# A change to a kernel

A Trainium2 kernel in Tile. Each change is traced through the code before it is run; then its result is given, and at the end why.

## The inputs

The reference program's inputs, by name, type and shape:

~~~text
L0_attn_x: float32 [8, 256, 128]
L0_attn_Wq: float32 [1024, 128]
L0_attn_Wk: float32 [1024, 128]
L0_attn_Wv: float32 [2048, 128]
L0_attn_Wb: float32 [16, 128]
L0_attn_Wa: float32 [16, 128]
L0_attn_A_log: float32 [16]
L0_attn_dt_bias: float32 [16]
L0_attn_Wo: float32 [128, 2048]
L0_attn_conv_q: float32 [1024, 4]
L0_attn_conv_k: float32 [1024, 4]
L0_attn_conv_v: float32 [2048, 4]
L0_ffn_weight: float32 [128, 128]
L1_attn_wq: float32 [128, 128]
L1_attn_wk: float32 [32, 128]
L1_attn_wv: float32 [32, 128]
L1_attn_wo: float32 [128, 128]
L1_ffn_Wr: float32 [8, 128]
L1_ffn_Wg: float32 [8, 512, 128]
L1_ffn_Wu: float32 [8, 512, 128]
L1_ffn_Wd: float32 [8, 128, 512]
~~~

## The kernel

This version passes the check below. Parts that the changes do not touch are left out, as marked.

~~~python
from contextlib import ExitStack
from typing import NamedTuple
import numpy as np
import concourse.bass as bass
import concourse.tile as tile
from concourse import mybir
from concourse._compat import with_exitstack
F32 = mybir.dt.float32
I32 = mybir.dt.int32
AF = mybir.ActivationFunctionType
ALU = mybir.AluOpType
AX = mybir.AxisListType
PSUM = bass.MemoryType.PSUM
DRAM = bass.MemoryType.DRAM
P = 128
B, T, D = 8, 256, 128
NT = B * T // P
H, DK, DV, KW = 16, 64, 128, 4
C = 64
NC = T // C
NPR = H // 2
HP = NPR // 2
NH = NPR // HP
S32 = 32
NKV, GS, HD = 4, 4, 8
E, DFF = 8, 512
NF = DFF // P
TS = T // P
LISTS = (8, 8)
XS = 8
# ... lines 31 to 37 left out
    same = row // C == col // C
# ... lines 39 to 76 left out
class Unit(NamedTuple):
    engine: str
    us: float
    needs: tuple = ()
    take: tuple = ()
    give: tuple = ()
    sets: tuple = ()
    late: float = 0.12
def merge(streams, slots):
    slots = {tag: [0.0] * n for tag, n in slots.items()}
    free, happened = {}, {}
    heads = [[0.0, next(s), s] for s in streams]
    while heads:
        able = []
        for k, (t, u, _) in enumerate(heads):
            short = any(len(slots[x]) < u.take.count(x) for x in u.take)
            if not short and all(e in happened for e in u.needs):
                ready = [happened[e] for e in u.needs] + [min(slots[x]) for x in u.take]
                able.append((max([t, free.get(u.engine, 0.0)] + ready), k))
        first = min(able)[0]
        at, k = min((x for x in able if x[0] <= first + SLACK), key=lambda x: x[1])
        u, stream = heads[k][1:]
        free[u.engine] = at + u.us
        done = at + u.us + u.late
        for x in u.take:
            slots[x].remove(min(slots[x]))
        for x in u.give:
            slots[x].append(done)
        for e in u.sets:
            happened[e] = done
        following = next(stream, None)
        if following is None:
# ... lines 109 to 115 stand in the diff
    mm = nc.tensor.matmul
    cp = ctx.enter_context(tc.tile_pool(name="const", bufs=1))
    x_in = a["x"].rearrange("(n p) d -> p n d", p=P)
    x_out = out.rearrange("(n p) d -> p n d", p=P)
    dram = ctx.enter_context(tc.tile_pool(name="dram", bufs=1, space=DRAM))
    x1 = dram.tile([P, NT, D], F32, name="x1")
    xTd = dram.tile([P, NT * P], F32, name="xTd")
    cst = cp.tile([P, N_CONST, P], F32, name="cst")
    nc.scalar.dma_start(cst, a["cst"])
    wab = cp.tile([P, 2, 2 * NPR], F32, name="wab")
    nc.scalar.dma_start(wab, a["wab"].rearrange("d p g i -> d p (g i)"))
    gate = cp.tile([P, 2, NPR], F32, name="gate")
    for j, name in enumerate(("A_log", "dt_bias")):
        for par in range(2):
            nc.scalar.dma_start(gate[C * par : C * par + C, j, :], a[name][par].partition_broadcast(C))
# ... lines 131 to 135 left out
    le64 = const(C_LE64)[:, :C]
# ... lines 137 to 142 left out
    def over_cols(v, n=P):
        return v.unsqueeze(2).to_broadcast([P, v.shape[1], n])
# ... lines 145 to 157 left out
    wp = gx.enter_context(tc.tile_pool(name="g_w", bufs=1))
# ... lines 159 to 164 left out
    pend = wp.tile(shape, F32, name="pend")
    wo = wp.tile([P, H, D], F32, name="wo")
    with tc.tile_pool(name="g_ln", bufs=2) as lp, tc.tile_pool(name="g_lp", bufs=4, space=PSUM) as pp:
        x = lp.tile([P, NT, D], F32, name="x", bufs=1)
        xT = lp.tile([P, NT * P], F32, name="xT", bufs=1)
# ... lines 170 to 172 left out
        for q in range(4):
            cols = slice(512 * q, 512 * (q + 1))
            xn = lp.tile([P, 4, D], F32, tag="ln_xn", name=f"xna{q}")
            layernorm(x[:, 4 * q : 4 * q + 4, :], xn, lp, f"a{q}")
            ps = pp.tile([P, 4, P], F32, tag="ps", name=f"lnpsa{q}")
# ... lines 178 to 181 left out
        ps = pp.tile([P, NBC, 2 * NPR], F32, tag="ps", name="gateps")
        for t in range(NBC):
            for par in range(2):
                rows = slice(C * par, C * par + C)
                mm(ps[rows, t, :], xT[:, t * C : (t + 1) * C], wab[:, par, :], start=True, stop=True)
        z = lp.tile(shape, F32, tag="rla", name="gate_z")
        e = lp.tile(shape, F32, tag="dm", name="gate_e")
        u = lp.tile(shape, F32, tag="rla", name="gate_u")
        r = lp.tile(shape, F32, tag="dm", name="gate_r")
# ... lines 191 to 198 left out
        nc.vector.scalar_tensor_tensor(e, z, -1.0, z, ALU.mult, ALU.min)
        nc.scalar.activation(e, e, AF.Exp)
        nc.scalar.activation(negA, gate[:, 0, :], AF.Exp)
        nc.vector.tensor_scalar(negA, negA, -1.0, None, ALU.mult)
        nc.vector.tensor_scalar(u, e, 1.0, None, ALU.add)
        nc.vector.scalar_tensor_tensor(e, u, -1.0, e, ALU.add, ALU.subtract)
        nc.vector.reciprocal(r, u)
        nc.vector.tensor_tensor(e, e, r, ALU.mult)
        nc.scalar.activation(u, u, AF.Ln)
        nc.vector.tensor_tensor(u, u, e, ALU.subtract)
        nc.vector.scalar_tensor_tensor(u, z, 0.0, u, ALU.max, ALU.add)
        nc.vector.tensor_tensor(la, u, over_chunks(negA), ALU.mult)
        for lhsT, dst, name in ((le, pin, "pin"), (gt, dec, "dec"), (cross, pend, "pend")):
            ps = pp.tile(shape, F32, tag="ps", name=f"{name}ps")
            mm(ps, lhsT, la, start=True, stop=True)
            nc.scalar.activation(dst, ps, AF.Exp)
    with (
        gx,
        tc.tile_pool(name="g_s", bufs=2) as sp,
        tc.tile_pool(name="g_b", bufs=2) as bp,
# ... lines 219 to 227 stand in the diff
            nc.gpsimd.memset(m, 0.0)
        def rsqrt(dst, src, tag):
            t = bp.tile(list(src.shape), F32, tag="rsq", name=f"rsq{tag}")
            bits = dst.bitcast(I32)
            nc.vector.tensor_scalar(bits, src.bitcast(I32), 1, None, ALU.logical_shift_right)
            nc.vector.tensor_scalar(bits, bits, -1.0, float(0x5F3759DF), ALU.mult, ALU.add)
            for _ in range(3):
                nc.vector.tensor_tensor(t, dst, dst, ALU.mult)
                nc.vector.scalar_tensor_tensor(t, t, -0.5, src, ALU.mult, ALU.mult)
                nc.vector.scalar_tensor_tensor(dst, t, 1.5, dst, ALU.add, ALU.mult)
# ... lines 238 to 243 left out
            )
        def rows(h):
            return slice(C * h, C * h + C)
        def chan(h):
            return rows(1 - h)
        def quad(h, k):
            return slice(C * h + S32 * k, C * h + S32 * k + S32)
# ... lines 251 to 258 stand in the diff
        small = [P, NC, NPR]
        def loads():
            for b, q in enumerate(seqs):
                yield Unit("SP", 0.5, take=("xT",), sets=(("xT", b),), late=2.5)
                q.xT = bp.tile([P, T], F32, tag="xT", name=f"xT{b}")
                nc.sync.dma_start(q.xT, xTd[:, b * T : (b + 1) * T])
        def weights(v):
            kind = "wv" if v else "w"
# ... lines 267 to 273 stand in the diff
            yield Unit("PE", 0.95, needs=needs + (("xT", b),), take=("pa", ytag) + take, give=(wtag,) + give, sets=sets, late=0.35)
            xT = seqs[b].xT
            ps = pa.tile([P, 2, T], F32, tag="pa", name=f"proj{y[1:]}")
            y = sp.tile([P, 2, T], F32, tag=ytag, name=y, bufs=4 if ytag == "y" else 2)
            for j in range(2):
                mm(ps[:, j, :], w()[:, j, :], xT, start=True, stop=True)
# ... lines 280 to 282 left out
            for j, i in enumerate((i0, i1)):
                yield Unit("DVE", 1.17, give=("pa",) if j else ())
                for s in range(1, KW):
                    nc.vector.scalar_tensor_tensor(
                        y[:, j, s:], ps[:, j, : T - s], conv[:, i, KW - 1 - s : KW - s], y[:, j, s:], ALU.mult, ALU.add
                    )
            yield Unit("ACT", 0.53, give=() if ytag == "y" else (ytag,), sets=(("silu", y.name),))
# ... lines 290 to 295 left out
            return y
        def channels(jobs):
            while jobs:
                b, n, i = jobs.pop(0)
                q = seqs[b]
                k = HP * n + i
# ... lines 302 to 308 stand in the diff
                )
                yield Unit("ACT", 0.53, sets=(("sq", b, k),))
                nc.scalar.activation(y, q.kq[n][:, i], AF.Square)
                q.sq[k] = y
        def norms():
            for b, q in enumerate(seqs):
                for n in range(NH):
                    yield Unit(
                        "PE",
                        0.3,
                        needs=tuple(("sq", b, HP * n + i) for i in range(HP)),
                        take=("pb",),
                        give=("y",) * HP,
                        late=1.0,
                    )
                    ps = pb.tile([P, 2 * T], F32, tag="ps", name=f"nr{b}_{n}")
                    for i in range(HP):
                        sums = q.sq[HP * n + i].rearrange("p s t -> p (s t)")
                        mm(ps[S32 * i : S32 * i + S32, :], heads, sums, start=True, stop=True)
                    yield Unit("ACT", 0.47, give=("pb",))
                    nr = sp.tile([P, 2, T], F32, tag="nr", name=f"nr{b}_{n}", bufs=1)
                    nc.scalar.copy(nr.rearrange("p s t -> p (s t)"), ps)
                    yield Unit("PE", 1.0, take=("pb",), late=0.3)
                    nps = pb.tile([P, 2, NC, HP], F32, tag="ps", name=f"nps{b}_{n}")
                    for s in range(2):
                        for c in range(NC):
                            for h in range(2):
                                cols = slice(c * C, (c + 1) * C)
                                mm(nps[rows(h), s, c, :], nr[:, s, cols], pick[:, h, :], start=True, stop=True)
                    yield Unit("DVE", 0.1, give=("pb",))
                    if n == 0:
                        q.nrm = bp.tile([P, 2, NC, NPR], F32, tag="nrm", name=f"nrm{b}")
                    nc.vector.tensor_scalar(
                        q.nrm[:, :, :, n * HP : (n + 1) * HP], nps, 1e-12, None, ALU.max
                    )
                yield Unit("DVE", 2.5, sets=(("rn", b),))
                bc = slice(b * NC, (b + 1) * NC)
                r2 = bp.tile(small, F32, tag="r2", name=f"r2{b}")
                q.rn = bp.tile(small, F32, tag="rn", name=f"rn{b}")
                rsqrt(q.rn, q.nrm[:, 0], f"k{b}")
                nc.vector.tensor_tensor(r2, q.rn, q.rn, ALU.mult)
                q.nbr = bp.tile(small, F32, tag="nbr", name=f"nbr{b}")
                nc.vector.scalar_tensor_tensor(q.nbr, beta[:, bc], -1.0, r2, ALU.mult, ALU.mult)
                q.nbp = bp.tile(small, F32, tag="nbp", name=f"nbp{b}")
                nc.vector.tensor_tensor(q.nbp, q.nbr, pin[:, bc], ALU.mult)
                yield Unit("POOL", 0.2, sets=(("nbh", b),))
                q.nbh = bp.tile([P, NH, NC, HP], F32, tag="nbh", name=f"nbh{b}")
                nc.gpsimd.tensor_copy(
                    q.nbh.rearrange("p n c i -> p c n i"), q.nbr.rearrange("p c (n i) -> p c n i", i=HP)
                )
        def values(jobs):
            while jobs:
                b, i = jobs.pop(0)
                q = seqs[b]
                n = i // HP
                tile_ = {}
                def dst():
# ... lines 366 to 372 stand in the diff
                    2 * NPR + 2 * i,
                    2 * NPR + 2 * i + 1,
                    dst,
                    f"yv{b}_{i}",
                    (("rn", b), ("wv", b, i)) + (() if first else (("vt", b, n),)),
                    take,
                    "yv",
                    "wv",
                    ("xT",) if i == NPR - 1 else (),
                    (("vt", b, n),) if first else (),
                )
                yield Unit("PE", 0.42, take=("pb",), late=0.3)
# ... lines 385 to 394 stand in the diff
                    tag = f"{b}_{c}"
                    yield Unit("POOL", 1.0, take=("rla",))
                    rla = gp.tile([P, NPR, C], F32, tag="rla", name=f"rla{tag}", bufs=1)
                    nc.gpsimd.tensor_tensor(
                        rla,
                        le64.unsqueeze(1).to_broadcast([P, NPR, C]),
                        over_cols(la[:, b * NC + c, :], C),
                        ALU.mult,
                    )
                    yield Unit("PE", 1.08, take=("pb", "dm"), give=() if c else ("rla",), late=0.2)
                    ps = pb.tile([P, NPR, C], F32, tag="ps", name=f"G{tag}")
                    mm(ps, gt, rla, start=True, stop=True)
                    if c > 0:
                        yield Unit("PE", 1.06, take=("pb", "pbs"), give=("rla",), late=0.2)
                        ps2 = pb.tile([P, NPR, C], F32, tag="ps", name=f"pb{tag}")
                        mm(ps2, cross, rla, start=True, stop=True)
                    yield Unit("ACT", 1.2, give=("pb",))
                    q.dm[c] = gp.tile([P, NPR, C], F32, tag="dm", name=f"dm{tag}")
                    nc.scalar.activation(q.dm[c], ps, AF.Exp)
                    if c > 0:
# ... lines 415 to 444 stand in the diff
                    for n in range(NH):
                        give = ("pbs",) if n == NH - 1 else ()
                        yield Unit(
                            "POOL", 0.69, needs=(("kk", b, c, n), ("pbs", b, c)), give=give, sets=(("qs", b, c, n),)
                        )
                        cols = slice(c * C, (c + 1) * C)
                        x = q.kq[n][:, :, 1, cols]
                        nc.gpsimd.tensor_tensor(x, x, q.pbs[c][:, n * HP : (n + 1) * HP], ALU.mult)
        def inverses():
            for b, q in enumerate(seqs):
                yield Unit("PE", 0.22, needs=(("nbh", b),), take=("pb",), late=0.3)
                ps = pb.tile([NC * NPR, P], F32, tag="ps", name=f"nbT{b}")
                nc.tensor.transpose(ps, q.nbh.rearrange("p n c i -> p (n c i)"), ident)
                yield Unit("DVE", 0.25, give=("pb",))
                nbT = gp.tile([NC * NPR, P], F32, tag="nbT", name=f"nbT{b}", bufs=1)
                nc.vector.tensor_copy(nbT, ps)
                yield Unit("SP", 2.5, late=0.1)
                nbd = gp.tile([P, S32], F32, tag="nbd", name=f"nbd{b}", bufs=1)
                for k in range(4):
                    ks = slice(S32 * k, S32 * k + S32)
                    nc.sync.dma_start(nbd[ks], nbT[:, ks])
                yield Unit("SP", 0.8, take=("md",))
                md = gp.tile([P, S32, S32], F32, tag="md", name=f"md{b}", bufs=1)
# ... lines 468 to 477 left out
                nb = gp.tile([P, S32, S32], F32, tag="nb", name=f"nb{b}", bufs=1)
# ... lines 479 to 482 left out
                for s in range(S32 - 1):
                    n, m = s + 1, S32 - 1 - s
                    last = s == S32 - 2
                    yield Unit("POOL", 2 * (0.23 + 0.0019 * n * m), give=("nb",) if last else (), late=0.05)
                    to = tmp[:, : n * m].rearrange("p (j t) -> p j t", t=m)
                    nc.gpsimd.tensor_tensor(
                        to,
                        md[:, :n, s : s + 1].to_broadcast([P, n, m]),
                        nb[:, s : s + 1, s + 1 :].to_broadcast([P, n, m]),
                        ALU.mult,
                    )
                    nc.gpsimd.tensor_tensor(md[:, :n, s + 1 :], md[:, :n, s + 1 :], to, ALU.add)
                yield Unit("SP", 0.5, give=("md",), late=2.5)
                inv = dp.tile([4, NC * NPR, S32, S32], F32, tag="inv", name=f"inv{b}")
                nc.sync.dma_start(inv.rearrange("k b j t -> (k b) j t"), md)
                yield Unit("SP", 2.4, take=("mt",), sets=(("mt", b),), late=2.8)
                q.mt = mts[b % 2]
                for k in range(4):
                    js = slice(S32 * (k % 2), S32 * (k % 2) + S32)
                    nc.sync.dma_start(
                        q.mt[S32 * k : S32 * k + S32, :, :, :, js].rearrange("j n c i t -> j (n c i) t"),
                        inv[k].rearrange("b j t -> j b t"),
# ... lines 505 to 539 stand in the diff
        steps = [(c, n) for c in range(NC) for n in range(NH)]
        def pairs(ps, ro, lhsT, rhs, start=True, stop=True):
            one = start and stop
            return [
                (ps[ro(h), i], lhsT(i, h), rhs(i, h), start and (one or i == 0), stop and (one or i == HP - 1))
                for i in range(HP)
                for h in range(2)
            ]
# ... lines 548 to 558 left out
        def by_tokens(b, s, ps):
            c, n = steps[s]
            cols = slice(c * C, (c + 1) * C)
            kq = seqs[b].kq[n]
            return pairs(ps, rows, lambda i, h: kq[chan(h), i, 0, cols], lambda i, h: ident[chan(h), chan(h)])
        def taking(s):
            c = steps[s][0]
            return (("kb",) if c > 0 else ()) + (("kd",) if c + 1 < NC else ())
        def take_tokens(b, s, ps):
            q = seqs[b]
# ... lines 569 to 575 stand in the diff
                ins = nc.vector.tensor_tensor(q.kd[s], ps, over_cols(dec[:, b * NC + c, hs], C), ALU.mult)
            return ins
# ... lines 578 to 588 stand in the diff
                    if n != which:
                        continue
# ... lines 591 to 597 stand in the diff
                    if c == 0:
# ... lines 599 to 614 stand in the diff
                                ky[:, 0], chan, lambda i, h: q.kb[s + 1][rows(h), i], lambda i, h: q.mt[rows(h), n1, c1, i]
                            )
# ... lines 617 to 637 stand in the diff
                            take=taking(s + 2),
                            give=done,
                            sets=() if against else (("ky", b, s),),
# ... lines 641 to 705 stand in the diff
                    nc.scalar.activation(sq, o, AF.Square)
                    yield Unit(
                        "DVE", 0.6, give=("osq",) + (("mt",) if s + 1 == len(steps) else ()), sets=(("ss", b, c, n),)
                    )
                    nc.vector.tensor_reduce(q.ss[:, c, hs], sq, AX.X, ALU.add)
        def outputs():
            for b, q in enumerate(seqs):
                for t in range(TS):
                    ct = slice(2 * t, 2 * t + 2)
                    if t == 0:
                        yield Unit("SP", 0.5, needs=(("M", b, 1),), late=2.5)
                        xr = bp.tile([P, 2, D], F32, tag="xr", name=f"xr{b}")
                        nc.sync.dma_start(xr, x_in[:, 2 * b : 2 * b + 2, :])
                    yield Unit("DVE", 2.5, needs=tuple(("ss", b, 2 * t + par, n) for par in range(2) for n in range(NH)))
                    if t == 0:
                        eps = bp.tile(small, F32, tag="eps", name=f"eps{b}")
                        nc.vector.tensor_scalar(eps, q.nrm[:, 1], 1e-6, None, ALU.mult)
                        rs = bp.tile(small, F32, tag="rs", name=f"rs{b}")
                    nc.vector.scalar_tensor_tensor(q.ss[:, ct], q.ss[:, ct], 1.0 / DV, eps[:, ct], ALU.mult, ALU.add)
                    rsqrt(rs[:, ct], q.ss[:, ct], f"o{b}_{t}")
                    oT = {}
# ... lines 727 to 747 stand in the diff
                                    yps[rows(par), :],
                                    oT[par, n][:, h // 2, rows(h % 2)],
                                    wo[:, 2 * HP * n + h, :],
# ... lines 751 to 757 stand in the diff
        qjobs = [(b, n, i) for b in range(B) for n, i in pairs_of]
        vjobs = [(b, i) for b in range(B) for i in range(NPR)]
        with tc.manual_schedule():
# ... lines 761 to 785 stand in the diff
        tc.tile_pool(name="t_w", bufs=1) as wp,
        tc.tile_pool(name="t_s", bufs=2) as sp,
        tc.tile_pool(name="t_pp", bufs=4, space=PSUM) as pp,
        tc.tile_pool(name="t_p2", bufs=2, space=PSUM) as p2,
    ):
        xb = [wp.tile([P, TS, D], F32, name=f"x{b}") for b in range(B)]
        for b in range(B):
            nc.sync.dma_start(xb[b], x1[:, TS * b : TS * b + TS, :])
        wf = wp.tile([P, D], F32, name="wf")
# ... lines 795 to 799 left out
        wv = wp.tile([P, NKV * HD], F32, name="wv")
        nc.sync.dma_start(wv, a["wv1"])
        wo1 = wp.tile([P, D], F32, name="wo1")
# ... lines 803 to 812 left out
        for q in range(4):
            cols = slice(q * E * DFF // 4, (q + 1) * E * DFF // 4)
# ... lines 815 to 823 left out
        def normed(x, tag):
            xn = sp.tile([P, TS, D], F32, tag="xn", name=f"xn{tag}", bufs=3)
            layernorm(x, xn, sp, tag)
            ps = pp.tile([P, TS, P], F32, tag="ps", name=f"lnps{tag}")
            for j in range(TS):
                nc.tensor.transpose(ps[:, j, :], xn[:, j, :], ident)
            xT = sp.tile([P, T], F32, tag="xT", name=f"xT{tag}", bufs=3)
            nc.scalar.copy(xT, ps.rearrange("p n t -> p (n t)"))
            return xn, xT
        def scores(b, j, m0, nk, qT, kT):
# ... lines 834 to 836 left out
            for g in range(NKV):
                rows = slice(32 * g, 32 * g + 32)
# ... lines 839 to 864 left out
                tp = pp.tile([P, nk, hb, P], F32, tag="ps", name=f"tp{tag}")
# ... lines 866 to 881 left out
        def context(b, j, nk, aT, va, den, x):
            hb = GS // nk
            av = pp.tile([P, P], F32, tag="ps", name=f"av{b}_{j}")
# ... lines 885 to 897 left out
            rows = sp.tile([P, NKV * GS, HD], F32, tag="rden", name=f"rden{b}_{j}")
            nc.gpsimd.tensor_copy(rows, den.rearrange("p g m -> p (g m)").unsqueeze(2).to_broadcast([P, NKV * GS, HD]))
            db = pp.tile([P, P], F32, tag="ps", name=f"db{b}_{j}")
            mm(db, rows.rearrange("p h d -> p (h d)"), ident, start=True, stop=True)
            nc.vector.tensor_tensor(cx, db, cx, ALU.mult)
            ps = pp.tile([P, D], F32, tag="ps", name=f"ao{b}_{j}")
            mm(ps, cx, wo1, start=True, stop=True)
            nc.vector.tensor_tensor(x[:, j, :], ps, x[:, j, :], ALU.add)
        def attention(b):
            x = xb[b]
            _, xT = normed(x, f"f{b}")
            ps = pp.tile([P, TS, D], F32, tag="ps", name=f"sl{b}")
# ... lines 910 to 913 left out
            _, xT = normed(x, f"t{b}")
            qT = sp.tile([P, T], F32, tag="qT", name=f"qT{b}")
            kT = sp.tile([P, GS, T], F32, tag="kT", name=f"kT{b}")
            ps = pp.tile([P, T], F32, tag="ps", name=f"q1_{b}")
# ... lines 918 to 920 left out
                ps = pp.tile([P, 2, T], F32, tag="ps", name=f"k1_{b}_{i}")
# ... lines 922 to 926 left out
            ps = pp.tile([P, TS, NKV, HD], F32, tag="ps", name=f"v1_{b}")
# ... lines 928 to 954 left out
        def route(b, seg):
            xn, xT = normed(xb[b], f"e{b}")
            n = slice(TS * b - seg.t0, TS * b - seg.t0 + TS)
            nc.sync.dma_start(seg.xn.rearrange("(n p) d -> p n d", p=P)[:, n, :], xn)
            ps = pp.tile([P, TS, E], F32, tag="ps", name=f"lg{b}")
# ... lines 960 to 962 left out
        def choose(seg):
            s, n = seg.s, seg.n
            def small(name):
# ... lines 966 to 997 left out
        def make_lists(seg):
            s, n, kt, hit = seg.s, seg.n, seg.kt, seg.hit
# ... lines 1000 to 1008 left out
            ps = pp.tile([P, n + 1, E], F32, tag="ps", name=f"place{s}")
# ... lines 1010 to 1021 left out
            tiles = tmp("tiles", [E])
# ... lines 1023 to 1030 left out
            first = tmp("first", [2, E])
# ... lines 1032 to 1057 left out
            ps = pp.tile([P, kt], F32, tag="ps", name=f"token{s}")
# ... lines 1059 to 1077 left out
        def experts(seg):
            s = seg.s
            def rows(k):
                tag = f"{s}_{k}"
                xs = sp.tile([P, D], F32, tag="xs", name=f"xs{tag}", bufs=XS)
                got = nc.gpsimd.indirect_dma_start(
                    out=xs,
                    out_offset=None,
                    in_=seg.xn,
                    in_offset=bass.IndirectOffsetOnAxis(ap=seg.tok[:, k : k + 1], axis=0),
                )
                seg.rows.append(got)
                ps = pp.tile([P, P], F32, tag="ps", name=f"xsT{tag}")
                nc.tensor.transpose(ps, xs, ident)
                xsT = sp.tile([P, P], F32, tag="xsT", name=f"xsT{tag}", bufs=3)
                nc.scalar.copy(xsT, ps)
                ev = nc.values_load(
                    seg.ex[0:1, k : k + 1],
                    engines=[mybir.EngineType.PE],
                    min_val=0,
                    max_val=E - 1,
                    skip_runtime_bounds_check_because="at most E - 1 by the minimum that was taken",
                )
                return k, ev, xsT
# ... lines 1102 to 1113 left out
                ps = pp.tile([P, NF, P], F32, tag="ps", name=f"hTp{tag}")
# ... lines 1115 to 1118 left out
                ps = pp.tile([P, D], F32, tag="ps", name=f"o{tag}")
# ... lines 1120 to 1249 left out
~~~

## The check

Each version is built for the chip and then run in the instruction-level simulator with its race detector on. The run must end, and the outputs must be finite and agree with the reference within bounds. A version can fail by a data race, a semaphore race, a deadlock, NaN or inf, wrong values, a read of memory that it has not written, or a refusal by the build. The simulator fills memory that was never written with NaN and refuses most reads of bytes that still belong to an earlier tile. Tile gives a tile its slot at its first write; tiles of one tag take their slots in the order in which the code first writes them, while other ready work may be reordered; a deadlock over slots is found when the kernel is built.

## Change 1, to the kernel above

~~~diff
--- before.py
+++ after.py
@@ -109,7 +109,7 @@
             heads.pop(k)
         else:
             heads[k] = [done, following, stream]
-SLACK = 0.15
+SLACK = 0.05
 @with_exitstack
 def block_kernel(ctx: ExitStack, tc: tile.TileContext, a, out):
     nc = tc.nc
@@ -219,9 +219,7 @@
         tc.tile_pool(name="g_g", bufs=2) as gp,
         tc.tile_pool(name="g_d", bufs=2, space=DRAM) as dp,
         tc.tile_pool(name="g_pa", bufs=2, space=PSUM) as pa,
-        tc.tile_pool(name="g_pb", bufs=2, space=PSUM) as pb,
-        tc.tile_pool(name="g_pk", bufs=1, space=PSUM) as pk,
-        tc.tile_pool(name="g_pp", bufs=3, space=PSUM) as pp,
+        tc.tile_pool(name="g_pb", bufs=6, space=PSUM) as pb,
     ):
         mts = [wp.tile([P, NH, NC, HP, C], F32, name=f"mt{i}") for i in range(2)]
         for m in mts:
@@ -251,8 +249,8 @@
         class Seq:
             def __init__(self):
                 self.w, self.wv, self.sq = [], [], {}
-                self.kq, self.vt, self.S = [None] * NH, [None] * NH, [None] * NH
-                self.dm, self.dz, self.pbs, self.at = {}, {}, {}, {}
+                self.kq, self.vt, self.S = [None] * NH, {}, [None] * NH
+                self.dm, self.pbs, self.at = {}, {}, {}
                 self.kb, self.kd, self.yn = {}, {}, {}
         seqs = [Seq() for _ in range(B)]
         pairs_of = [(n, i) for n in range(NH) for i in range(HP)]
@@ -267,7 +265,7 @@
             for b, q in enumerate(seqs):
                 for k in range(NPR):
                     yield Unit("SP", 0.5, needs=(("xT", b),), take=(kind,), sets=((kind, b, k),), late=2.3)
-                    w = sp.tile([P, 2, P], F32, tag=kind, name=f"{kind}{b}_{k}", bufs=3)
+                    w = sp.tile([P, 2, P], F32, tag=kind, name=f"{kind}{b}_{k}", bufs=2)
                     nc.sync.dma_start(w, a["wqkv"][NPR + k if v else k])
                     (q.wv if v else q.w).append(w)
         def projected(b, w, i0, i1, dst, y, needs, take, ytag, wtag, give=(), sets=()):
@@ -302,7 +300,7 @@
                 take, needs, sets = (("kq",), (), (("kq", b, n),)) if i == 0 else ((), (("kq", b, n),), ())
                 def dst():
                     if q.kq[n] is None:
-                        q.kq[n] = bp.tile([P, HP, 2, T], F32, tag="kq", name=f"kq{b}_{n}", bufs=4)
+                        q.kq[n] = bp.tile([P, HP, 2, T], F32, tag="kq", name=f"kq{b}_{n}", bufs=5)
                     return q.kq[n][:, i]
                 y = yield from projected(
                     b, lambda: q.w[k], NPR + k, k, dst, f"y{b}_{k}", (("w", b, k),) + needs, take, "y", "w", sets=sets
@@ -366,7 +364,7 @@
                     tile_["v"] = sp.tile([P, NC, 2, C], F32, tag="vT", name=f"vT{b}_{i}")
                     return tile_["v"].rearrange("p c h t -> p h c t")
                 first = i % HP == 0
-                take = ("vT",) + (("vt",) if first else ())
+                take = ("vT",) + (("vt",) * TS if first else ())
                 yield from projected(
                     b,
                     lambda: q.wv[i],
@@ -385,10 +383,14 @@
                 ps = pb.tile([P, NC, DV], F32, tag="ps", name=f"vps{b}_{i}")
                 for c in range(NC):
                     nc.tensor.transpose(ps[:, c, :], tile_["v"][:, c].rearrange("p h t -> p (h t)"), ident)
-                yield Unit("DVE", 0.6, give=("pb", "vT"), sets=(("v", b, i),))
-                if q.vt[n] is None:
-                    q.vt[n] = bp.tile([P, NC, HP, DV], F32, tag="vt", name=f"vt{b}_{n}", bufs=4)
-                nc.vector.tensor_tensor(q.vt[n][:, :, i % HP, :], ps, over_cols(q.rn[:, :, i], DV), ALU.mult)
+                yield Unit("DVE", 0.7, give=("pb", "vT"), sets=(("v", b, i),))
+                for t in range(TS):
+                    if (n, t) not in q.vt:
+                        q.vt[n, t] = bp.tile([P, 2, HP, DV], F32, tag="vt", name=f"vt{b}_{n}_{t}", bufs=6)
+                    cs = slice(2 * t, 2 * t + 2)
+                    nc.vector.tensor_tensor(
+                        q.vt[n, t][:, :, i % HP, :], ps[:, cs], over_cols(q.rn[:, cs, i], DV), ALU.mult
+                    )
         def decays():
             for b, q in enumerate(seqs):
                 for c in range(NC):
@@ -415,30 +417,29 @@
                         yield Unit("ACT", 0.53, give=("pb",), sets=(("pbs", b, c),))
                         q.pbs[c] = gp.tile([P, NPR, C], F32, tag="pb", name=f"pbs{tag}", bufs=1)
                         nc.scalar.activation(q.pbs[c], ps2, AF.Exp)
-                    yield Unit("POOL", 1.0, take=("dz",), sets=(("dm", b, c),))
-                    q.dz[c] = gp.tile([P, NPR, C], F32, tag="dz", name=f"dz{tag}", bufs=1)
-                    nc.gpsimd.tensor_tensor(q.dz[c], q.dm[c], le64.unsqueeze(1).to_broadcast([P, NPR, C]), ALU.mult)
+                    yield Unit("POOL", 1.0, sets=(("dm", b, c),))
+                    nc.gpsimd.tensor_tensor(q.dm[c], q.dm[c], le64.unsqueeze(1).to_broadcast([P, NPR, C]), ALU.mult)
         def chunks():
             for b, q in enumerate(seqs):
                 for c in range(NC):
                     cols = slice(c * C, (c + 1) * C)
                     for n in range(NH):
-                        take = ("pb", "nlt") if (c, n) == (0, 0) else ("pb",)
+                        take = ("pb", "at") + (("nlt",) if (c, n) == (0, 0) else ())
                         needs = tuple(("sq", b, HP * n + i) for i in range(HP))
                         yield Unit("PE", 0.77, needs=needs + (("dm", b, c),), take=take, late=0.3)
                         if (c, n) == (0, 0):
-                            q.nlt = bp.tile([P, NH, NC, HP, C], F32, tag="nlt", name=f"nlt{b}", bufs=1)
+                            q.nlt = bp.tile([P, NH, NC, HP, C], F32, tag="nlt", name=f"nlt{b}", bufs=2)
                         ps = pb.tile([P, HP, 2, C], F32, tag="ps", name=f"kk{b}_{c}_{n}")
                         for i in range(HP):
                             for h in range(2):
                                 k = q.kq[n][chan(h), i]
                                 mm(ps[rows(h), i], k[:, 0, cols], k[:, :, cols], start=True, stop=True)
-                        give = ("pb",) + (("dm", "dz") if n == NH - 1 else ())
-                        yield Unit("DVE", 0.67, take=("at",), give=give, sets=(("kk", b, c, n),))
+                        give = ("pb",) + (("dm",) if n == NH - 1 else ())
+                        yield Unit("DVE", 0.67, give=give, sets=(("kk", b, c, n),))
                         hs = slice(n * HP, (n + 1) * HP)
                         nc.vector.tensor_tensor(q.nlt[:, n, c], ps[:, :, 0, :], q.dm[c][:, hs], ALU.mult)
-                        q.at[c, n] = bp.tile([P, HP, C], F32, tag="at", name=f"at{b}_{c}_{n}", bufs=16)
-                        nc.vector.tensor_tensor(q.at[c, n], ps[:, :, 1, :], q.dz[c][:, hs], ALU.mult)
+                        q.at[c, n] = bp.tile([P, HP, C], F32, tag="at", name=f"at{b}_{c}_{n}", bufs=14)
+                        nc.vector.tensor_tensor(q.at[c, n], ps[:, :, 1, :], q.dm[c][:, hs], ALU.mult)
         def decayed():
             for b, q in enumerate(seqs):
                 for c in range(1, NC):
@@ -505,35 +506,35 @@
                     )
         def below():
             for b, q in enumerate(seqs):
-                yield Unit("DVE", 1.2, needs=(("mt", b),), take=("nb",))
-                m00 = gp.tile([P, NH, NC, HP, S32], F32, tag="nb", name=f"m00{b}", bufs=1)
+                yield Unit("DVE", 1.2, needs=(("mt", b),), take=("m00",))
+                m00 = gp.tile([P, NH, NC, HP, S32], F32, tag="m00", name=f"m00{b}", bufs=1)
                 nc.vector.transpose(
                     m00.rearrange("p n c i t -> p (n c i) t"),
                     q.mt[:, :, :, :, 0:S32].rearrange("p n c i t -> p (n c i) t"),
                 )
                 for n in range(NH):
-                    yield Unit("PE", 1.35, take=("pk",), give=("nlt", "nb") if n == NH - 1 else (), late=0.3)
-                    ps = pk.tile([P, NC, HP, S32], F32, tag="ps", name=f"X{b}_{n}")
+                    yield Unit("PE", 1.35, take=("pb",), give=("nlt", "m00") if n == NH - 1 else (), late=0.3)
+                    ps = pb.tile([P, NC, HP, S32], F32, tag="ps", name=f"X{b}_{n}")
                     for c in range(NC):
                         for i in range(HP):
                             for h in range(2):
                                 q0 = quad(h, 0)
                                 mm(ps[quad(h, 1), c, i], q.nlt[q0, n, c, i, S32:], m00[q0, n, c, i], start=True, stop=True)
-                    yield Unit("DVE", 1.4, give=("pk",))
+                    yield Unit("DVE", 1.4, give=("pb",))
                     xs = gp.tile([P, NC, HP, S32], F32, tag="xs", name=f"xs{b}_{n}")
                     for h in range(2):
                         q1 = quad(h, 1)
                         nc.vector.tensor_tensor(
                             xs[q1], ps[q1], q.nbh[q1, n].unsqueeze(3).to_broadcast([S32, NC, HP, S32]), ALU.mult
                         )
-                    yield Unit("PE", 1.2, take=("pk",), late=0.3)
-                    ps = pk.tile([P, NC, HP, S32], F32, tag="ps", name=f"M{b}_{n}")
+                    yield Unit("PE", 1.2, take=("pb",), late=0.3)
+                    ps = pb.tile([P, NC, HP, S32], F32, tag="ps", name=f"M{b}_{n}")
                     for c in range(NC):
                         for i in range(HP):
                             for h in range(2):
                                 q1 = quad(h, 1)
                                 mm(ps[quad(h, 0), c, i], xs[q1, c, i], q.mt[q1, n, c, i, S32:], start=True, stop=True)
-                    yield Unit("ACT", 1.15, give=("pk",), sets=(("M", b, n),))
+                    yield Unit("ACT", 1.15, give=("pb",), sets=(("M", b, n),))
                     for h in range(2):
                         q0 = quad(h, 0)
                         nc.scalar.copy(q.mt[q0, n, :, :, S32:], ps[q0])
@@ -569,7 +570,7 @@
             c, n = steps[s]
             hs = slice(n * HP, (n + 1) * HP)
             if c > 0:
-                q.kb[s] = gp.tile([P, HP, C], F32, tag="kb", name=f"kb{b}_{c}_{n}", bufs=3)
+                q.kb[s] = gp.tile([P, HP, C], F32, tag="kb", name=f"kb{b}_{c}_{n}", bufs=2)
                 ins = nc.vector.tensor_tensor(q.kb[s], ps, over_cols(q.nbp[:, c, hs], C), ALU.mult)
             if c + 1 < NC:
                 q.kd[s] = gp.tile([P, HP, C], F32, tag="kd", name=f"kd{b}_{c}_{n}", bufs=4)
@@ -578,11 +579,11 @@
         def recurrence(which):
             for b, q in enumerate(seqs):
                 if which == 0:
-                    yield Unit("PE", 1.0, needs=(("M", b, 0),), take=("pk",), late=0.3)
+                    yield Unit("PE", 1.0, needs=(("M", b, 0),), take=("pb",), late=0.3)
                     q.ss = bp.tile(small, F32, tag="ss", name=f"ss{b}")
-                    ky = pk.tile([P, 2, HP, C], F32, tag="ps", name=f"kt{b}")
+                    ky = pb.tile([P, 2, HP, C], F32, tag="ps", name=f"kt{b}")
                     side_by_side(by_tokens(b, 0, ky[:, 0]), by_tokens(b, 1, ky[:, 1]))
-                    yield Unit("DVE", 0.67, take=taking(0) + taking(1), give=("pk",), sets=(("ky", b, -1),))
+                    yield Unit("DVE", 0.67, take=taking(0) + taking(1), give=("pb",), sets=(("ky", b, -1),))
                     for s in range(2):
                         take_tokens(b, s, ky[:, s])
                 for s, (c, n) in enumerate(steps):
@@ -591,7 +592,6 @@
                     tag = f"{b}_{c}_{n}"
                     hs = slice(n * HP, (n + 1) * HP)
                     cols = slice(c * C, (c + 1) * C)
-                    s_in = q.S[n]
                     against = s + 1 < len(steps) and steps[s + 1][0] > 0
                     tokens = s + 2 < len(steps)
                     needs = (("ky", b, s - 1), ("M", b, n), ("M", b, steps[(s + 1) % len(steps)][1]))
@@ -599,16 +599,16 @@
                         needs += tuple(("v", b, HP * n + i) for i in range(HP))
                     yield Unit(
                         "PE",
-                        1.2 + 0.3 * (against + tokens),
+                        0.8 + 0.3 * (against + tokens),
                         needs=needs,
-                        take=("pp", "pk"),
+                        take=("pb", "pb"),
                         give=("kb",) if against else (),
                         late=0.3,
                     )
-                    ws_ps = pp.tile([P, HP, DV], F32, tag="ps", name=f"W{tag}")
+                    ws_ps = pb.tile([P, HP, DV], F32, tag="ps", name=f"W{tag}")
                     more = []
                     if s + 1 < len(steps):
-                        ky = pk.tile([P, 2, HP, C], F32, tag="ps", name=f"ky{tag}")
+                        ky = pb.tile([P, 2, HP, C], F32, tag="ps", name=f"ky{tag}")
                         if against:
                             n1, c1 = steps[s + 1][1], steps[s + 1][0]
                             more += pairs(
@@ -617,21 +617,21 @@
                         if tokens:
                             more += by_tokens(b, s + 2, ky[:, 1])
                     else:
-                        ky = pk.tile([P, 1], F32, tag="ps", name=f"end{tag}")
+                        ky = pb.tile([P, 1], F32, tag="ps", name=f"end{tag}")
                         more.append((ky[rows(0)], ident[chan(0), chan(0)], ident[chan(0), C : C + 1], True, True))
                     side_by_side(
                         pairs(
                             ws_ps,
                             rows,
                             lambda i, h: q.mt[rows(h), n, c, i],
-                            lambda i, h: q.vt[n][rows(h), c, i],
+                            lambda i, h: q.vt[n, c // 2][rows(h), c % 2, i],
                             stop=c == 0,
                         ),
                         more,
                     )
                     taken = None
                     if tokens:
-                        done = () if against else ("pk",)
+                        done = () if against else ("pb",)
                         yield Unit(
                             "DVE",
                             0.33 * len(taking(s + 2)),
@@ -641,65 +641,64 @@
                         )
                         taken = take_tokens(b, s + 2, ky[:, 1])
                     if s + 1 == len(steps):
-                        yield Unit("ACT", 0.15, give=("pk",), sets=(("ky", b, s),))
+                        yield Unit("ACT", 0.15, give=("pb",), sets=(("ky", b, s),))
                         mark = gp.tile([P, 1], F32, tag="mark", name=f"mark{tag}")
                         taken = nc.scalar.copy(mark[rows(0)], ky[rows(0)])
                     elif against:
-                        yield Unit("ACT", 0.3, take=("yn",), give=("pk",), sets=(("ky", b, s),))
+                        yield Unit("ACT", 0.3, take=("yn",), give=("pb",), sets=(("ky", b, s),))
                         q.yn[s + 1] = gp.tile([P, HP, C], F32, tag="yn", name=f"yn{b}_{s + 1}", bufs=2)
                         ins = nc.scalar.copy(q.yn[s + 1], ky[:, 0])
                         taken = taken or ins
                     if c > 0:
-                        yield Unit("PE", 2.3, needs=(("qs", b, c, n), ("ky", b, s - 1)), take=("pp",), give=("yn",), late=0.3)
-                        o_ps = pp.tile([P, HP, DV], F32, tag="ps", name=f"O{tag}")
+                        yield Unit("PE", 1.5, needs=(("qs", b, c, n), ("ky", b, s - 1)), take=("pb",), give=("yn",), late=0.3)
+                        o_ps = pb.tile([P, HP, DV], F32, tag="ps", name=f"O{tag}")
                         side_by_side(
                             pairs(
-                                o_ps, rows, lambda i, h: q.kq[n][chan(h), i, 1, cols], lambda i, h: s_in[chan(h), i], stop=False
+                                o_ps, rows, lambda i, h: q.kq[n][chan(h), i, 1, cols], lambda i, h: q.S[n][chan(h), i], stop=False
                             ),
                             [],
                         )
                         added, _ = side_by_side(
-                            pairs(ws_ps, rows, lambda i, h: q.yn[s][chan(h), i], lambda i, h: s_in[chan(h), i], start=False), []
+                            pairs(ws_ps, rows, lambda i, h: q.yn[s][chan(h), i], lambda i, h: q.S[n][chan(h), i], start=False), []
                         )
                         for ins in added:
                             order(ins, taken)
-                    yield Unit("ACT", 0.47, take=("ws",), give=("pp",))
-                    ws = gp.tile([P, HP, DV], F32, tag="ws", name=f"ws{tag}", bufs=3)
+                    yield Unit("ACT", 0.47, take=("ws",), give=() if c + 1 < NC else ("pb",))
+                    ws = gp.tile([P, HP, DV], F32, tag="ws", name=f"ws{tag}", bufs=2)
                     nc.scalar.copy(ws, ws_ps)
                     state = c + 1 < NC
                     last = c == NC - 1
                     yield Unit(
                         "PE",
-                        1.9 if state else 1.2,
-                        take=("pp",) * (state + (c == 0)),
+                        1.4 if state else 1.0,
+                        take=("pb",) if c == 0 else (),
                         give=("at",) + (("kd",) if state else ()) + (("kq",) if last else ()),
                         late=0.3,
                     )
                     if c == 0:
-                        o_ps = pp.tile([P, HP, DV], F32, tag="ps", name=f"O{tag}")
+                        o_ps = pb.tile([P, HP, DV], F32, tag="ps", name=f"O{tag}")
                     to_state = []
                     if state:
-                        s_out = gp.tile([P, HP, DV], F32, tag=f"S{n}", name=f"S{tag}")
-                        ps_s = pp.tile([P, HP, DV], F32, tag="ps", name=f"Sp{tag}")
-                        to_state = pairs(ps_s, chan, lambda i, h: q.kd[s][rows(h), i], lambda i, h: ws[rows(h), i])
+                        if c == 0:
+                            q.S[n] = gp.tile([P, HP, DV], F32, tag=f"S{n}", name=f"S{b}_{n}", bufs=1)
+                        S = q.S[n]
+                        to_state = pairs(ws_ps, chan, lambda i, h: q.kd[s][rows(h), i], lambda i, h: ws[rows(h), i])
                     side_by_side(
                         to_state,
                         pairs(o_ps, rows, lambda i, h: q.at[c, n][rows(h), i], lambda i, h: ws[rows(h), i], start=c == 0),
                     )
                     if state and c == 0:
-                        yield Unit("ACT", 0.47, give=("pp",))
-                        nc.scalar.copy(s_out, ps_s)
+                        yield Unit("ACT", 0.47, give=("pb",))
+                        nc.scalar.copy(S, ws_ps)
                     elif state:
-                        yield Unit("DVE", 1.03, give=("pp",))
+                        yield Unit("DVE", 1.03, give=("pb",))
                         for i in range(HP):
                             h = n * HP + i
                             nc.vector.scalar_tensor_tensor(
-                                s_out[:, i], s_in[:, i], pend[:, b * NC + c, h : h + 1], ps_s[:, i], ALU.mult, ALU.add
+                                S[:, i], S[:, i], pend[:, b * NC + c, h : h + 1], ws_ps[:, i], ALU.mult, ALU.add
                             )
-                    if state:
-                        q.S[n] = s_out
-                    o = q.vt[n][:, c]
-                    yield Unit("ACT", 0.47, give=("pp", "ws"))
+                    o = q.vt[n, c // 2][:, c % 2]
+                    yield Unit("ACT", 0.47, give=("pb", "ws"))
                     nc.scalar.copy(o, o_ps)
                     yield Unit("ACT", 0.53, take=("osq",))
                     sq = gp.tile([P, HP, DV], F32, tag="osq", name=f"osq{tag}", bufs=1)
@@ -727,21 +726,22 @@
                     for n in range(NH):
                         for par in range(2):
                             c = 2 * t + par
-                            o = q.vt[n][:, c]
+                            o = q.vt[n, t][:, par]
                             yield Unit("ACT", 1.17)
                             for i in range(HP):
                                 h = n * HP + i
                                 nc.scalar.activation(o[:, i], o[:, i], AF.Copy, scale=rs[:, c, h : h + 1])
-                            yield Unit("PE", 0.52, take=("pp",), give=("vt",) if t and par else (), late=0.3)
-                            ps = pp.tile([P, HP, P], F32, tag="ps", name=f"oTps{b}_{c}_{n}")
+                            yield Unit("PE", 0.52, take=("pb",), give=("vt",) if par else (), late=0.3)
+                            ps = pb.tile([P, HP, P], F32, tag="ps", name=f"oTps{b}_{c}_{n}")
                             for i in range(HP):
                                 nc.tensor.transpose(ps[:, i, :], o[:, i, :], ident)
-                            yield Unit("DVE", 0.6, take=("oT",), give=("pp",))
-                            oT[par, n] = gp.tile([P, HP, P], F32, tag="oT", name=f"oT{b}_{c}_{n}", bufs=3)
+                            yield Unit("DVE", 0.6, take=("oT",), give=("pb",))
+                            oT[par, n] = gp.tile([P, HP, P], F32, tag="oT", name=f"oT{b}_{c}_{n}", bufs=4)
                             nc.vector.tensor_copy(oT[par, n], ps)
-                        yield Unit("PE", 1.9, take=() if n else ("pp",), give=("oT",) * 2, late=0.35)
+                    for n in range(NH):
+                        yield Unit("PE", 1.9, take=() if n else ("pb",), give=("oT",) * 2, late=0.35)
                         if n == 0:
-                            yps = pp.tile([P, D], F32, tag="ps", name=f"yps{b}_{t}")
+                            yps = pb.tile([P, D], F32, tag="ps", name=f"yps{b}_{t}")
                         for h in range(2 * HP):
                             for par in range(2):
                                 mm(
@@ -751,7 +751,7 @@
                                     start=(n == 0 and h == 0),
                                     stop=(n == NH - 1 and h == 2 * HP - 1),
                                 )
-                    yield Unit("DVE", 0.2, give=("pp",))
+                    yield Unit("DVE", 0.2, give=("pb",))
                     nc.vector.tensor_tensor(xr[:, t, :], yps, xr[:, t, :], ALU.add)
                 yield Unit("SP", 0.5)
                 nc.sync.dma_start(x1[:, 2 * b : 2 * b + 2, :], xr)
@@ -761,25 +761,25 @@
             merge(
                 [
                     below(),
+                    recurrence(0),
                     chunks(),
-                    decays(),
+                    recurrence(1),
                     decayed(),
+                    weights(False),
                     norms(),
-                    inverses(),
-                    recurrence(0),
-                    recurrence(1),
-                    outputs(),
-                    values(vjobs),
-                    values(vjobs),
                     channels(qjobs),
                     channels(qjobs),
+                    values(vjobs),
+                    outputs(),
                     loads(),
+                    values(vjobs),
                     weights(True),
-                    weights(False),
+                    inverses(),
+                    decays(),
                 ],
                 dict(
-                    xT=2, w=3, wv=3, pa=2, y=4, yv=2, kq=4, pb=2, vT=2, vt=4, rla=1, dm=2, pbs=1, dz=1, nlt=1, at=16,
-                    md=1, nb=1, mt=2, pk=1, pp=3, kb=3, kd=4, yn=2, ws=3, osq=1, oT=3,
+                    xT=2, w=2, wv=2, pa=2, y=4, yv=2, kq=5, pb=6, vT=2, vt=6, rla=1, dm=2, pbs=1, nlt=2, at=14,
+                    md=1, nb=1, m00=1, mt=2, kb=2, kd=4, yn=2, ws=2, osq=1, oT=4,
                 ),
             )
     with (
~~~

### Trace

1. Hunks in order.
   - `SLACK` goes from 0.15 to 0.05.
   - PSUM pools `pk` (1) and `pp` (3) go; `pb` grows to 6.
   - `Seq`: `vt` becomes a dict, `dz` goes.
   - Tags `w`/`wv` go 3 to 2, `kq` 4 to 5.
   - `vt` splits into two half tiles per `n`, `bufs=6`, `take` of `("vt",) * TS`.
   - `dz` goes; `dm` is masked in place.
   - `chunks` takes `at` on PE; `nlt` 2, `at` 14.
   - `below` gets tag `m00`; its banks come from `pb`.
   - `kb` 2, `ws` 2. `S{n}` becomes one tile updated in place, and the state product goes into `ws_ps`.
   - `outputs` runs four transposes before both projection units; `oT` 4.
   - `merge` streams are reordered and the slot table rewritten.

2. PSUM space. `pa` holds `[P, 2, T]`, 2 x 256 x 4 = 2048 bytes, one bank, twice. `pb` tiles: `[P, HP, DV]` is 4 x 128 x 4 = 2048; `ky` is 2 x 4 x 64 x 4 = 2048; `X` is 4 x 4 x 32 x 4 = 2048. Then 2 + 6 = 8 banks, all the bank count the Trainium skill gives on its PSUM page. It fits exactly.

3. SBUF growth, in KiB: `w`,`wv` -2; `kq` +8; `vt` 32 to 24, -8; `dz` -2; `nlt` +8; `at` -2; `m00` +4; `kb` -1; `ws` -2; two `S` tags -4; `oT` +2. Net +1 KiB. The full total needs left-out lines (`cst`, `conv`, `tmp` sizes), so it cannot be formed. A small risk remains.

4. Does masking `dm` in place spoil `nlt`? Before, `nlt` used the unmasked factor. `rla[j,t] = le64[j,t]*la[j]`, then `mm(ps, gt, rla)` sums `la` after source p up to t, and `at` was already masked by `le64`, so partition is source and column is time. Printed readers: `q.nlt[q0, n, c, i, S32:]` has source 0..31 and time 32..63, inside the mask. `nb[:, s : s + 1, s + 1 :]` takes column > row, inside the mask if `nb` holds the diagonal blocks; the loading lines are left out. The printed entries used are multiplied by one. The GpSimd operands are both SBUF, which is legal.

5. Can `ws_ps` be reused for the state? The c = 0 order is: W matmuls write `ws_ps`; `nc.scalar.copy(ws, ws_ps)` reads; `to_state = pairs(ws_ps, chan, ...)` overwrites; the ACT copy to `S` reads. The state matmuls need `ws` as moving operand, and Tile also sees the write after read. `start and stop` is true, so every state matmul starts its own region and nothing old accumulates. All `chan(h)`, all `i` are written, so the 128 partitions read are new data.

6. At c = 1: W opens with start on `i == 0` only, `stop=False`. The later `added` matmuls use `start=False`, and `for ins in added: order(ins, taken)` still separates the two row tiles. Is there now a row-tile clash in `ws_ps`, since `to_state` goes from `rows(h)` to `chan(h)` where `added` went from `chan(h)` to `rows(h)`? The ACT copy of `ws` lies between: it waits for `added`, and the state matmuls wait for it. The question closes there.

7. `S` in place. At c = 1, `O` and `added` read `q.S[n][chan(h), i]`; the lambdas are called inside `pairs` at once. The DVE line `S[:, i], S[:, i], pend..., ws_ps[:, i]` follows in code, elementwise, with one PSUM tensor input. At c = 3 no state is written; the next sequence's `S` at c = 0 is a new tile on the one slot, after the c = 3 reads in the same stream. No later instruction of that stream needs the old tile.

8. `vt` indices: c = 0 uses `[n, 0][.., 0]`, c = 3 uses `[n, 1][.., 1]`. The writer covers `cs` 0..1 into t = 0 and 2..3 into t = 1, for every `i % HP`; the W needs at c = 0 list all four `v` events. `o` overwrites the chunk after W has read it. `outputs` gives one `vt` after `par` 1 for each (t, n), four per sequence against 2 + 2 taken.

9. `oT`: four tiles are written for (par, n), then n = 0 returns two and n = 1 two. Slots 4; `yps` takes `pb` only at n = 0 and the DVE add gives it. Balanced.

10. `pb` count in `recurrence`. Each step takes two, then one for `O`. At s = 0, `against` is false and `done` gives `ky`; at s = 1 the ACT unit gives it; at s = 6 the ACT unit again; at s = 7 the mark unit. `ws_ps` is given by the `ws` copy only when c = 3, else by the state unit. `o_ps` is given at the `o` copy. Three in, three out everywhere.

11. Can six banks jam? Held while waiting for another: W of each recurrence (2), one `ky` beside a delayed neighbour, and the `G` bank of `decays` waiting for `pbs`. That is four or so; the projection, norms, `below`, `chunks`, `values` and `yps` uses end without taking a second bank. An `O` unit can therefore get one.

12. Reduced slots. `kb[s+1]` is given by the PE unit of step s before `kb[s+2]` is taken, so two suffice. `ws`: one per stream, two streams. `kd` peaks at s..s+3, four. `yn`: two live, and a third waits for an earlier `O`, which step 11 serves. `at`: eight belong to one sequence, leaving six for the next. `vt`: the next sequence gets its n = 0 pair, and its n = 1 pair waits for `outputs`, which needs only the older sequence. `nlt` is returned by `below`, `m00` likewise.

13. `y` has four slots and `norms` wants four `sq` of one half. Could the second `channels` stream run i = 0 of the next half before i = 3 of this one? `weights` delivers in order, the job with i = 3 is popped earlier, and each job keeps its stream busy about 2.3 µs on DVE, so i = 3 normally takes its slot first. It is possible if PE or the `pa` slots hold that stream back; the printed times do not show it. Open, but weak.

14. Weighing. All changed names (`q.vt[n, t]`, `q.S[n]`, `m00`) have writers before readers, and the removed `dz`, `pk`, `pp` have no printed use left. The riskiest new access is the state matmul into `ws_ps`, closed by the `nc.scalar.copy(ws, ws_ps)` between. Remaining doubts are the +1 KiB of SBUF and a jam in `merge`. The forecast is a pass.

Verdict before the run: it passes the check (chance of passing: 80 in 100).

### Result

The version deadlocked.

~~~text
DeadlockException: Deadlock detected!
Tile nrm2_1396 (needed by I-1397, InstTensorScalarPtr from kernel.py::339) is waiting for a slot of tag 'nrm' of pool 'g_b' (bufs=2); all of that tag's slots are held by nrm0_464, nrm1_897.
If the tiles on a line above must be live at the same time, raise bufs= for their tag or give some of them another tag.
  line 1246, in kernel: with tile.TileContext(nc, schedule_with_timeline_sim=True) as tc:
~~~

## Trying a fix

The message says `nrm2_1396`, first written by I-1397 at line 339, the `tensor_scalar` into `q.nrm` in `norms`, finds both slots of `nrm` held by `nrm0_464` and `nrm1_897`. The last reader of `nrm0` is the `eps` line in `outputs` at `t == 0`. `merge` has no slot named `nrm`, so nothing puts that reader before the third write. With `kq=4`, sequences 0 and 1 held all four tiles, and `kq2_0` waited for a half of sequence 0 to reach c = 3. With `kq=5` it is taken at once, so the n = 0 norms of sequence 2 can be emitted before `eps0`; in DVE order the write then waits for a read behind it. The repair is to count `nrm`. `rn`, `nbp`, `nbh` and `ss` have other ties.

~~~diff
--- before.py
+++ after.py
@@ -316,5 +316,5 @@
                         0.3,
                         needs=tuple(("sq", b, HP * n + i) for i in range(HP)),
-                        take=("pb",),
+                        take=("pb",) + (("nrm",) if n == 0 else ()),
                         give=("y",) * HP,
                         late=1.0,
@@ -716,5 +716,10 @@
                         xr = bp.tile([P, 2, D], F32, tag="xr", name=f"xr{b}")
                         nc.sync.dma_start(xr, x_in[:, 2 * b : 2 * b + 2, :])
-                    yield Unit("DVE", 2.5, needs=tuple(("ss", b, 2 * t + par, n) for par in range(2) for n in range(NH)))
+                    yield Unit(
+                        "DVE",
+                        2.5,
+                        needs=tuple(("ss", b, 2 * t + par, n) for par in range(2) for n in range(NH)),
+                        give=("nrm",) if t == 0 else (),
+                    )
                     if t == 0:
                         eps = bp.tile(small, F32, tag="eps", name=f"eps{b}")
@@ -780,5 +785,5 @@
                 dict(
                     xT=2, w=2, wv=2, pa=2, y=4, yv=2, kq=5, pb=6, vT=2, vt=6, rla=1, dm=2, pbs=1, nlt=2, at=14,
-                    md=1, nb=1, m00=1, mt=2, kb=2, kd=4, yn=2, ws=2, osq=1, oT=4,
+                    md=1, nb=1, m00=1, mt=2, kb=2, kd=4, yn=2, ws=2, osq=1, oT=4, nrm=2,
                 ),
             )
~~~

`norms` now takes `nrm` before its first bank of a sequence, and `outputs` gives it with the unit that emits `eps`, so the third write follows the first tile's last read. While it waits, only `y` and `kq` tiles of the younger sequence stay held, and the older one needs none of them. No space is added. The risk is a second fault hidden behind this one, such as another uncounted tag or a jam over `pb`; a pass is more likely. Chance of passing: 80 in 100.

The patched version passed the check.

The run confirms that counting `nrm` ends the deadlock, and no second fault showed; nothing was run on a chip. The patch cures the fault and keeps both slots and `kq=5`. It gives up an overlap: sequence 2's sums now wait for sequence 0's `eps` unit, three units before the one that first writes the tile. Its "only `y` and `kq` tiles" is false: `xT2` is held as well, until `values` returns it, and `w` tiles of sequence 2 can be held too. Its "taken at once" is also too strong: `kq2_0` no longer waits for a `kq` return, but its projection still needs `xT2`, which waits until `values` of sequence 0 gives back an `xT` slot.

## Why change 1 failed

The deciding rule comes from the message and the stated check: a tile written in an engine's fixed order needs a free slot, so the last reader of the tile it replaces, if it is on the same engine, must come earlier in that order. `merge` guarantees this for the tags in its slot table. Before the change, `nrm` was protected by the four `kq` slots and by `eps` work that normally came before a c = 3 return; that was timing, not a tie. The shares of `SLACK` and of the new stream order were not run separately.

On a chip. The build stops while the instructions are being ordered, so no program exists and nothing reaches a chip.

The trace in hindsight. Step 12 was too narrow, though its counts hold. It recounted "Reduced slots" against their takes and gives, but `kq`, whose count rose, was only priced in bytes in step 3 ("`kq` +8"). That tacitly treated more slots as safe, although `kq` was also what held `norms` back from sequence 2.

No step compared the tags written by `bp.tile` with the keys of the slot table. That comparison brings up `nrm`, absent from `dict(...)`, with a reader as late as `outputs`. It also brings up `rn`, `nbr`, `nbp` and `nbh`, but these are written after both halves' norms, and `kq2_1` still needs a return from a recurrence.

Step 14 left "a jam in `merge`" as a doubt, but the fault is a tag that `merge` did not count. The doubt of step 13 over `y` is on lines the patched version keeps, and that version passed.

To carry over. When a hand-ordered schedule gets more slots for one counted tag, list the uncounted tags that its old limit held back, and check each one's last reader against the first write of the tile that reuses its slot.
